# A change to a kernel

A Trainium2 kernel in raw Bass. Each change is traced through the code before it is run; then its result is given, and at the end why.

## The inputs

The reference program's inputs, by name, type and shape:

~~~text
r_dense_features: float32 [512, 128]
ids: int32 [512, 26]
tbl_0: float32 [12500, 128]
tbl_1: float32 [12500, 128]
tbl_2: float32 [1000, 128]
tbl_3: float32 [1000, 128]
tbl_4: float32 [12500, 128]
tbl_5: float32 [1000, 128]
tbl_6: float32 [1000, 128]
tbl_7: float32 [125000, 128]
tbl_8: float32 [1250, 128]
tbl_9: float32 [1000, 128]
tbl_10: float32 [1000, 128]
tbl_11: float32 [1250, 128]
tbl_12: float32 [1000, 128]
tbl_13: float32 [1000, 128]
tbl_14: float32 [1250, 128]
tbl_15: float32 [1000, 128]
tbl_16: float32 [12500, 128]
tbl_17: float32 [12500, 128]
tbl_18: float32 [1000, 128]
tbl_19: float32 [1000, 128]
tbl_20: float32 [12500, 128]
tbl_21: float32 [12500, 128]
tbl_22: float32 [1250, 128]
tbl_23: float32 [12500, 128]
tbl_24: float32 [1250, 128]
tbl_25: float32 [1000, 128]
W_top1: float32 [607, 512]
b_top1: float32 [512]
W_top2: float32 [512, 256]
b_top2: float32 [256]
W_top3: float32 [256, 1]
~~~

## The kernel

This version passes the check below.

~~~python
from contextlib import ExitStack
import concourse.bass as bass
from concourse import mybir
F32 = mybir.dt.float32
F32R = mybir.dt.float32r
I32 = mybir.dt.int32
ALU = mybir.AluOpType
ACT = mybir.ActivationFunctionType
P = 128
SLOTS = 27
PAD = 32
SPG = P // PAD
GROUPS = P // SPG
BATCH = 4
BANK = 512
GPB = 4
UNIT = 2 * GPB
SPAN = SLOTS // 2 + 1
PAIRS = SLOTS * (SLOTS - 1) // 2
PAIR_TILES = [(a, min(a + P, PAIRS)) for a in range(0, PAIRS, P)]
LOOKUPS = 7
RING = 3
AHEAD = (2,1,1,1)
def look_rows(vocabulary):
    return max(n for n in range(1, P + 1) if vocabulary % n == 0)
def pair_rows(dense_dim, order):
    def row(a, b):
        return dense_dim + a * (SLOTS - 1) - a * (a - 1) // 2 + b - a - 1
    feature = [0] + [f + 1 for f in order]
    rows = []
    for k in range(1, SPAN + 1):
        for c in range(SLOTS - 1):
            rows.append(row(*sorted(feature[s] for s in divmod(c * SLOTS + c + k, SLOTS))))
    return rows[:PAIRS]
def dlrm_tower(nc, dense, gather_ids, look_ids, gather_tables, look_tables,
               w_dense_a, w_pairs, w_dense_b, w2, columns, out):
    B, D = dense.shape
    F, L = len(gather_tables), len(look_tables)
    TILES = B // P
    N1, N2 = w2.shape
    C1, C2 = N1 // P, N2 // P
    LP = look_rows(look_tables[0].shape[0])
    LC = look_tables[0].shape[0] // LP
    BATCHES = [range(a, min(a + BATCH, F)) for a in range(0, F, BATCH)]
    NB = len(BATCHES)
    UNITS = GROUPS // UNIT
    assert D == P and L + F == SLOTS - 1
    with ExitStack() as ctx:
        def sb(name, shape, dt=F32):
            return ctx.enter_context(nc.sbuf_tensor(name, shape, dt))
        def psum(name, shape):
            return ctx.enter_context(nc.psum_tensor(name, shape, F32))
        def sem(name):
            return ctx.enter_context(nc.semaphore(name))
        ids_sb = sb("ids_sb", [P, TILES, F], I32)
        look_ids_sb = sb("look_ids_sb", [P, L, B], I32)
        look_sb = sb("look_sb", [LP, L, LC, D])
        row_of = sb("row_of", [LP, LC])
        look_hi = sb("look_hi", [LP, RING, LC, D], F32R)
        look_lo = sb("look_lo", [LP, RING, LC, D], F32R)
        one_hot = sb("one_hot", [LP, RING, LC, B], F32R)
        dense_sb = sb("dense_sb", [P, TILES, D])
        early = sb("early", [P, 1 + L, B])
        rows = sb("rows", [P, F, D])
        feats = sb("feats", [P, GROUPS, SPG, PAD])
        gram_sb = sb("gram_sb", [P, SLOTS, GROUPS])
        dots_pad = sb("dots_pad", [P, SLOTS + 1, PAD])
        dots = sb("dots", [P, (SLOTS + 1) * SLOTS])
        pairs = sb("pairs", [P, SPAN * (SLOTS - 1)])
        pairs_t = sb("pairs_t", [P, len(PAIR_TILES), P])
        h1 = sb("h1", [P, C1, P])
        h2 = sb("h2", [P, C2, P])
        y = sb("y", [1, B])
        ident = sb("ident", [P, P])
        wd_sb = sb("wd_sb", [P, 2, N1])
        wp_sb = sb("wp_sb", [P, len(PAIR_TILES), N1])
        w2_sb = sb("w2_sb", [P, C1, N2])
        columns_sb = sb("columns_sb", [P, C1 + 2 * C2])
        b1_sb, b2_sb, w3_sb = (columns_sb[:, a:b] for a, b in ((0, C1), (C1, C1 + C2), (C1 + C2, C1 + 2 * C2)))
        turn_ps = psum("turn_ps", [P, 2, BATCH, P])
        gram_ps = psum("gram_ps", [P, 2 * UNIT // GPB, BANK])
        pair_ps = psum("pair_ps", [P, BANK])
        l23_ps = psum("l23_ps", [P, BANK])
        def h1_ps(c):
            return gram_ps[:, c, 0:P]
        def h2_ps(m):
            return (pair_ps if m == 0 else l23_ps)[:, 0:P]
        assert C1 == 2 * UNIT // GPB and C2 == 2
        y_ps = l23_ps[0:1, P:2 * P]
        ids_loaded = sem("ids_loaded")
        look_ids_loaded = [sem(f"look_ids_loaded_{i}") for i in range(L)]
        dense_loaded = sem("dense_loaded")
        look_loaded = [sem(f"look_loaded_{i}") for i in range(L)]
        columns_loaded = sem("columns_loaded")
        weights_loaded = sem("weights_loaded")
        gathered = [sem(f"gathered_{f}") for f in range(F)]
        zeroed = sem("zeroed")
        ident_made = sem("ident_made")
        rows_numbered = sem("rows_numbered")
        pads_zeroed = sem("pads_zeroed")
        dense_turned = sem("dense_turned")
        dense_kept = sem("dense_kept")
        early_placed = sem("early_placed")
        hot_made = sem("hot_made")
        hi_made = sem("hi_made")
        lo_made = sem("lo_made")
        looked = sem("looked")
        look_kept = sem("look_kept")
        turned = sem("turned")
        kept = sem("kept")
        gram_done = sem("gram_done")
        drawn_dve = sem("drawn_dve")
        drawn_act = sem("drawn_act")
        dots_turned = sem("dots_turned")
        dots_packed = sem("dots_packed")
        pairs_packed = sem("pairs_packed")
        pairs_turned = sem("pairs_turned")
        pairs_kept = sem("pairs_kept")
        l1_done = sem("l1_done")
        h1_kept = sem("h1_kept")
        l2_done = sem("l2_done")
        h2_kept = sem("h2_kept")
        l3_done = sem("l3_done")
        y_kept = sem("y_kept")
        y_stored = sem("y_stored")
        def keep_batch(copy, j):
            first, n = 1 + L + BATCHES[j][0], len(BATCHES[j])
            src = turn_ps[:, j % 2, 0:n, :].rearrange("p f (s q) -> p s q f", s=SPG)
            return copy(feats[:, :, :, first:first + n].rearrange("p q s f -> p s q f"), src)
        def look_ps(i):
            return (pair_ps, l23_ps)[i % 2]
        def draw_block(copy, u, s):
            at = slice(s * PAD, (s + 1) * PAD)
            bank = (u % 2) * (UNIT // GPB)
            src = gram_ps[at, bank:bank + UNIT // GPB, 0:GPB * SPG * SLOTS].rearrange(
                "p h (l s c) -> p h l s c", l=GPB, s=SPG)[:, :, :, s, :]
            dst = gram_sb[at, :, u * UNIT:(u + 1) * UNIT].rearrange("p c (h l) -> p h l c", l=GPB)
            return copy(dst, src)
        def first_turned_after(i):
            skip = max(L - NB, 0)
            return range(max(i - skip, 0), i - skip + 1) if i < L - 1 else range(max(i - skip, 0), NB)
        block = ctx.enter_context(nc.Block())
        @block.sync
        def _(sp):
            sp.dma_start(ids_sb[:], gather_ids.rearrange("(t p) f -> p t f", p=P)).then_inc(ids_loaded, 16)
            for i in range(L):
                sp.dma_start(look_ids_sb[:, i, :], look_ids[i].partition_broadcast(P)).then_inc(look_ids_loaded[i], 16)
                sp.dma_start(look_sb[:, i, :, :].rearrange("p k d -> p (k d)"),
                             look_tables[i].rearrange("(p k) d -> p (k d)", k=LC)).then_inc(look_loaded[i], 16)
                if i == 0:
                    sp.dma_start(dense_sb[:], dense.rearrange("(t p) d -> p t d", p=P)).then_inc(dense_loaded, 16)
            sp.dma_start(wd_sb[:, 0, :], w_dense_a).then_inc(weights_loaded, 16)
            sp.dma_start(wd_sb[:, 1, :], w_dense_b).then_inc(weights_loaded, 16)
            sp.dma_start(columns_sb[:], columns).then_inc(columns_loaded, 16)
            for i, (a, b) in enumerate(PAIR_TILES):
                sp.dma_start(wp_sb[0:b - a, i, :], w_pairs[a:b, :]).then_inc(weights_loaded, 16)
            sp.dma_start(w2_sb[:], w2.rearrange("(c p) n -> p c n", p=P)).then_inc(weights_loaded, 16)
            sp.wait_ge(y_kept, TILES)
            sp.dma_start(out.rearrange("b o -> o b"), y[:]).then_inc(y_stored, 16)
            sp.wait_ge(y_stored, 16)
        WEIGHTS = 16 * (3 + len(PAIR_TILES))
        @block.gpsimd
        def _(pool):
            nc.gpsimd.memset(ident[:], 0.0).then_inc(zeroed, 1)
            nc.gpsimd.iota(row_of[:], [[1, LC]], base=0, channel_multiplier=LC,
                           allow_small_or_imprecise_dtypes=True).then_inc(rows_numbered, 1)
            pool.wait_ge(zeroed, 1)
            nc.gpsimd.affine_select(out=ident[:], in_=ident[:], compare_op=ALU.not_equal, fill=1.0, base=0,
                                    pattern=[[-1, P]], channel_multiplier=1).then_inc(ident_made, 1)
            pool.wait_ge(ids_loaded, 16)
            for t in range(TILES):
                for j, which in enumerate(BATCHES):
                    if t >= 1:
                        pool.wait_ge(turned, (t - 1) * NB + j + 1)
                    for f in which:
                        nc.gpsimd.indirect_dma_start(
                            out=rows[:, f, :], out_offset=None, in_=gather_tables[f],
                            in_offset=bass.IndirectOffsetOnAxis(ap=ids_sb[:, t, f:f + 1], axis=0)
                        ).then_inc(gathered[f], 16)
        @block.tensor
        def _(pe):
            def look_up(i):
                pe.wait_ge(hot_made, i + 1)
                pe.wait_ge(lo_made, i + 1)
                if i >= 2:
                    pe.wait_ge(look_kept, i - 1)
                for k in range(LC):
                    for part in (look_hi, look_lo):
                        last = nc.tensor.matmul(look_ps(i)[:, 0:B], part[:, i % RING, k, :],
                                                one_hot[:, i % RING, k, :], start=(k == 0 and part is look_hi),
                                                stop=(k == LC - 1 and part is look_lo))
                last.then_inc(looked, 1)
            def turn(t, j):
                if j >= 2:
                    pe.wait_ge(kept, t * NB + j - 1)
                for at, f in enumerate(BATCHES[j]):
                    pe.wait_ge(gathered[f], (t + 1) * 16)
                    last = nc.tensor.transpose(turn_ps[:, j % 2, at, :], rows[:, f, :], ident[:])
                last.then_inc(turned, 1)
            def gram(t):
                pe.wait_ge(kept, (t + 1) * NB)
                pe.wait_ge(early_placed, t + 1)
                for u in range(UNITS):
                    if u >= 2:
                        pe.wait_ge(drawn_dve, t * UNITS + u - 1)
                        pe.wait_ge(drawn_act, t * UNITS + u - 1)
                    for i in range(UNIT):
                        q = u * UNIT + i
                        at = i % GPB * SPG * SLOTS
                        dst = gram_ps[:, (u % 2) * (UNIT // GPB) + i // GPB, at:at + SPG * SLOTS]
                        last = nc.tensor.matmul(dst.rearrange("p (s c) -> p s c", s=SPG),
                                                feats[:, q, :, :].rearrange("p s c -> p (s c)"),
                                                feats[:, q, :, 0:SLOTS], start=True, stop=True)
                    last.then_inc(gram_done, 1)
            def layer1_dense(t):
                for c in range(C1):
                    drawn = t * UNITS + UNITS - 1 + c // (UNIT // GPB)
                    pe.wait_ge(drawn_dve, drawn)
                    pe.wait_ge(drawn_act, drawn)
                    for half in range(2):
                        nc.tensor.matmul(h1_ps(c), wd_sb[:, half, c * P:(c + 1) * P],
                                         early[:, 0, bass.ds(t * P, P)], start=(half == 0), stop=False)
            def turn_pairs(t):
                pe.wait_ge(pairs_packed, t + 1)
                for i, (a, b) in enumerate(PAIR_TILES):
                    last = nc.tensor.transpose(pair_ps[0:b - a, i * P:(i + 1) * P], pairs[:, a:b], ident[:])
                last.then_inc(pairs_turned, 1)
            def layer1_pairs(t):
                for c in range(C1):
                    for i, (a, b) in enumerate(PAIR_TILES):
                        pe.wait_ge(pairs_kept, t * 2 + (1 if b - a == P else 2))
                        last = nc.tensor.matmul(h1_ps(c), wp_sb[0:b - a, i, c * P:(c + 1) * P],
                                                pairs_t[0:b - a, i, :], start=False,
                                                stop=(i == len(PAIR_TILES) - 1))
                    last.then_inc(l1_done, 1)
            def layer2(t):
                for c in range(C1):
                    pe.wait_ge(h1_kept, t * C1 + c + 1)
                    for m in range(C2):
                        last = nc.tensor.matmul(h2_ps(m), w2_sb[:, c, m * P:(m + 1) * P], h1[:, c, :],
                                                start=(c == 0), stop=(c == C1 - 1))
                        if c == C1 - 1:
                            last.then_inc(l2_done, 1)
            def layer3(t):
                pe.wait_ge(h2_kept, (t + 1) * C2)
                for m in range(C2):
                    last = nc.tensor.matmul(y_ps, w3_sb[:, m:m + 1], h2[:, m, :], start=(m == 0), stop=(m == C2 - 1))
                last.then_inc(l3_done, 1)
            def tile(t, ahead):
                gram(t)
                layer1_dense(t)
                todo = list(range(NB)) if ahead else []
                for step, share in ((turn_pairs, AHEAD[0]), (layer1_pairs, AHEAD[1]), (layer2, AHEAD[2]),
                                    (layer3, AHEAD[3])):
                    for j in todo[:share]:
                        turn(t + 1, j)
                    todo = todo[share:]
                    step(t)
                for j in todo:
                    turn(t + 1, j)
            pe.wait_ge(ident_made, 1)
            pe.wait_ge(dense_loaded, 16)
            for t in range(TILES):
                last = nc.tensor.transpose(turn_ps[:, 1, t, :], dense_sb[:, t, :], ident[:])
            last.then_inc(dense_turned, 1)
            for i in range(L):
                look_up(i)
                if i == 0:
                    pe.wait_ge(dense_kept, 1)
                for j in first_turned_after(i):
                    turn(0, j)
            pe.wait_ge(weights_loaded, WEIGHTS)
            with pe.Fori(0, TILES - 1) as t:
                tile(t, True)
            tile(TILES - 1, False)
        @block.vector
        def _(dve):
            def make_hot(i):
                for k in range(LC):
                    last = nc.vector.tensor_scalar(one_hot[:, i % RING, k, :], look_ids_sb[0:LP, i, :],
                                                   row_of[:, k:k + 1], None, ALU.is_equal)
                last.then_inc(hot_made, 1)
            def tile(t):
                for u in range(UNITS):
                    dve.wait_ge(gram_done, t * UNITS + u + 1)
                    draw_block(nc.vector.tensor_copy, u, 0)
                    draw_block(nc.vector.tensor_copy, u, 1).then_inc(drawn_dve, 1)
                dve.wait_ge(drawn_dve, (t + 1) * UNITS)
                dve.wait_ge(drawn_act, (t + 1) * UNITS)
                nc.vector.transpose(dots_pad[:, 0:SLOTS, :].rearrange("p c f -> p (c f)"),
                                    gram_sb[:].rearrange("p c q -> p (c q)")).then_inc(dots_turned, 1)
                dve.wait_ge(dots_turned, t + 1)
                nc.vector.tensor_copy(dots[:].rearrange("p (c f) -> p c f", f=SLOTS),
                                      dots_pad[:, :, 0:SLOTS]).then_inc(dots_packed, 1)
                dve.wait_ge(dots_packed, t + 1)
                nc.vector.tensor_copy(pairs[:].rearrange("p (k c) -> p k c", k=SPAN),
                                      dots[:, 1:1 + (SLOTS - 1) * (SLOTS + 1)].rearrange(
                                          "p (c k) -> p k c", k=SLOTS + 1)[:, 0:SPAN, :]).then_inc(pairs_packed, 1)
                dve.wait_ge(pairs_turned, t + 1)
                whole = PAIRS // P
                nc.vector.tensor_copy(pairs_t[:, 0:whole, :],
                                      pair_ps[:, 0:whole * P].rearrange("p (i b) -> p i b", b=P)
                                      ).then_inc(pairs_kept, 1)
                rest = PAIRS - whole * P
                nc.vector.tensor_copy(pairs_t[0:rest, whole, :], pair_ps[0:rest, whole * P:(whole + 1) * P]
                                      ).then_inc(pairs_kept, 1)
                for c in range(C1):
                    dve.wait_ge(l1_done, t * C1 + c + 1)
                    nc.vector.tensor_scalar(h1[:, c, :], h1_ps(c), b1_sb[:, c:c + 1], 0.0,
                                            ALU.add, ALU.max).then_inc(h1_kept, 1)
                for m in range(C2):
                    dve.wait_ge(l2_done, t * C2 + m + 1)
                    nc.vector.tensor_scalar(h2[:, m, :], h2_ps(m), b2_sb[:, m:m + 1], 0.0,
                                            ALU.add, ALU.max).then_inc(h2_kept, 1)
                dve.wait_ge(l3_done, t + 1)
                nc.vector.tensor_copy(y[:, bass.ds(t * P, P)], y_ps).then_inc(y_kept, 1)
            nc.vector.memset(feats[:, :, :, SLOTS:PAD], 0.0).then_inc(pads_zeroed, 1)
            nc.vector.memset(dots_pad[:, SLOTS, :], 0.0).then_inc(pads_zeroed, 1)
            dve.wait_ge(pads_zeroed, 2)
            dve.wait_ge(rows_numbered, 1)
            for i in range(L):
                dve.wait_ge(look_ids_loaded[i], 16)
                if i >= RING:
                    dve.wait_ge(looked, i - RING + 1)
                make_hot(i)
                dve.wait_ge(hi_made, i + 1)
                nc.vector.tensor_tensor(look_lo[:, i % RING, :, :], look_sb[:, i, :, :],
                                        look_hi[:, i % RING, :, :].bitcast(F32), ALU.subtract).then_inc(lo_made, 1)
            dve.wait_ge(columns_loaded, 16)
            with dve.Fori(0, TILES - 1) as t:
                tile(t)
            tile(TILES - 1)
        @block.scalar
        def _(act):
            def make_hi(i):
                act.wait_ge(look_loaded[i], 16)
                if i >= RING:
                    act.wait_ge(looked, i - RING + 1)
                nc.scalar.copy(look_hi[:, i % RING, :, :], look_sb[:, i, :, :]).then_inc(hi_made, 1)
            def place_early(t):
                nc.scalar.copy(feats[:, :, :, 0:1 + L].rearrange("p q s f -> p s q f"),
                               early[:, :, bass.ds(t * P, P)].rearrange("p f (s q) -> p s q f", s=SPG)
                               ).then_inc(early_placed, 1)
            def keep(t, j):
                act.wait_ge(turned, t * NB + j + 1)
                keep_batch(nc.scalar.copy, j).then_inc(kept, 1)
            def tile(t, ahead):
                for u in range(UNITS):
                    act.wait_ge(gram_done, t * UNITS + u + 1)
                    draw_block(nc.scalar.copy, u, 2)
                    draw_block(nc.scalar.copy, u, 3).then_inc(drawn_act, 1)
                todo = list(range(NB)) if ahead else []
                if ahead:
                    place_early(t + 1)
                for j in todo:
                    keep(t + 1, j)
            make_hi(0)
            act.wait_ge(dense_turned, 1)
            nc.scalar.copy(early[:, 0, :].rearrange("p (t b) -> p t b", b=P), turn_ps[:, 1, :, :]).then_inc(dense_kept, 1)
            make_hi(1)
            for i in range(L):
                if i + 2 < L:
                    make_hi(i + 2)
                act.wait_ge(looked, i + 1)
                nc.scalar.copy(early[:, 1 + i, :], look_ps(i)[:, 0:B]).then_inc(look_kept, 1)
                for j in first_turned_after(i):
                    keep(0, j)
            act.wait_ge(dense_kept, 1)
            act.wait_ge(look_kept, L)
            place_early(0)
            with act.Fori(0, TILES - 1) as t:
                tile(t, True)
            tile(TILES - 1, False)
TABLES = SLOTS - 1
def kernel(**inputs):
    import numpy as np
    import concourse.bacc as bacc
    from concourse.bass_utils import run_bass_kernel_spmd
    w1 = np.asarray(inputs["W_top1"])
    dense = np.asarray(inputs["r_dense_features"])
    ids = np.asarray(inputs["ids"])
    B, D = dense.shape
    sizes = [inputs[f"tbl_{i}"].shape[0] for i in range(TABLES)]
    looked = [i for i in range(TABLES) if sizes[i] == min(sizes)][:LOOKUPS]
    order = looked + [i for i in range(TABLES) if i not in looked]
    arrays = {"dense": dense, "gather_ids": ids[:, order[LOOKUPS:]], "look_ids": ids[:, looked].T}
    for i in range(TABLES):
        arrays[f"tbl_{i}"] = np.asarray(inputs[f"tbl_{i}"])
    arrays["w_dense_a"] = w1[:D]
    arrays["w_pairs"] = w1[pair_rows(D, order)]
    arrays["w_dense_b"] = w1[-D:]
    arrays["w2"] = np.asarray(inputs["W_top2"])
    arrays["columns"] = np.concatenate([np.asarray(inputs[name]).reshape(-1, P).T
                                        for name in ("b_top1", "b_top2", "W_top3")], axis=1)
    arrays = {name: np.ascontiguousarray(a) for name, a in arrays.items()}
    nc = bacc.Bacc("TRN2", target_bir_lowering=False, num_devices=1)
    aps = {name: nc.dram_tensor(name, a.shape, mybir.dt.from_np(a.dtype), kind="ExternalInput").ap()
           for name, a in arrays.items()}
    out = nc.dram_tensor("out", (B, 1), F32, kind="ExternalOutput").ap()
    tables = [aps[f"tbl_{i}"] for i in order]
    dlrm_tower(nc, aps["dense"], aps["gather_ids"], aps["look_ids"], tables[LOOKUPS:], tables[:LOOKUPS],
               aps["w_dense_a"], aps["w_pairs"], aps["w_dense_b"], aps["w2"], aps["columns"], out)
    result = run_bass_kernel_spmd(nc, [arrays], core_ids=[0])
    return result.results[0]["out"]
~~~

## The check

Each version is built for the chip and then run in the instruction-level simulator with its race detector on. The run must end, and the outputs must be finite and agree with the reference within bounds. A version can fail by a data race, a semaphore race, a deadlock, NaN or inf, wrong values, a read of memory that it has not written, or a refusal by the build. The simulator fills memory that was never written with NaN and refuses most reads of bytes that still belong to an earlier tile. The race detector takes semaphore waits and drains, with what follows from them, as order. Queue order serves between TensorE's matmuls and transposes, except in the row-tile case below; on another engine it does not order a compute instruction's write after an earlier compute instruction's read, whatever the distance. It also counts as data races, when nothing orders them, two engines on one PSUM bank and 32-partition quadrant, reads included; two matmuls from different row tiles of one tiling mode into one bank and quadrant; and two Pool instructions in which different Q7 cores both read or both write the same 16 partitions, the cores being counted from each operand's start partition. A wait on an engine's compute instruction covers its earlier compute instructions. Most reads of SBUF or PSUM bytes last written under another tensor's name are refused, padding included.

## Change 1, to the kernel above

~~~diff
--- before.py
+++ after.py
@@ -20,7 +20,11 @@
 PAIR_TILES = [(a, min(a + P, PAIRS)) for a in range(0, PAIRS, P)]
 LOOKUPS = 7
 RING = 3
-AHEAD = (2,1,1,1)
+LOADED = 5
+SPAN_TILES = 2
+AHEAD = (2, 1, 1, 1)
+AHEAD_LOOKING = (0, 0, 1, 1)
+GAP_CHUNKS = (6, 5, 5)
 def look_rows(vocabulary):
     return max(n for n in range(1, P + 1) if vocabulary % n == 0)
 def pair_rows(dense_dim, order):
@@ -37,6 +41,8 @@
     B, D = dense.shape
     F, L = len(gather_tables), len(look_tables)
     TILES = B // P
+    SPANS = TILES // SPAN_TILES
+    SB = SPAN_TILES * P
     N1, N2 = w2.shape
     C1, C2 = N1 // P, N2 // P
     LP = look_rows(look_tables[0].shape[0])
@@ -54,14 +60,14 @@
             return ctx.enter_context(nc.semaphore(name))
         ids_sb = sb("ids_sb", [P, TILES, F], I32)
         look_ids_sb = sb("look_ids_sb", [P, L, B], I32)
-        look_sb = sb("look_sb", [LP, L, LC, D])
         row_of = sb("row_of", [LP, LC])
-        look_hi = sb("look_hi", [LP, RING, LC, D], F32R)
-        look_lo = sb("look_lo", [LP, RING, LC, D], F32R)
-        one_hot = sb("one_hot", [LP, RING, LC, B], F32R)
+        look_sb = sb("look_sb", [LP, LOADED, LC, D])
+        look_hi = sb("look_hi", [LP, L, LC, D], F32R)
+        look_lo = sb("look_lo", [LP, L, LC, D], F32R)
+        one_hot = sb("one_hot", [LP, RING, LC, SB], F32R)
         dense_sb = sb("dense_sb", [P, TILES, D])
         early = sb("early", [P, 1 + L, B])
-        rows = sb("rows", [P, F, D])
+        rows = sb("rows", [P, SPAN_TILES, F, D])
         feats = sb("feats", [P, GROUPS, SPG, PAD])
         gram_sb = sb("gram_sb", [P, SLOTS, GROUPS])
         dots_pad = sb("dots_pad", [P, SLOTS + 1, PAD])
@@ -80,20 +86,20 @@
         turn_ps = psum("turn_ps", [P, 2, BATCH, P])
         gram_ps = psum("gram_ps", [P, 2 * UNIT // GPB, BANK])
         pair_ps = psum("pair_ps", [P, BANK])
-        l23_ps = psum("l23_ps", [P, BANK])
+        look_ps = psum("look_ps", [P, BANK])
         def h1_ps(c):
             return gram_ps[:, c, 0:P]
         def h2_ps(m):
-            return (pair_ps if m == 0 else l23_ps)[:, 0:P]
+            return pair_ps[:, m * P:(m + 1) * P]
         assert C1 == 2 * UNIT // GPB and C2 == 2
-        y_ps = l23_ps[0:1, P:2 * P]
+        y_ps = pair_ps[0:1, C2 * P:(C2 + 1) * P]
         ids_loaded = sem("ids_loaded")
         look_ids_loaded = [sem(f"look_ids_loaded_{i}") for i in range(L)]
         dense_loaded = sem("dense_loaded")
         look_loaded = [sem(f"look_loaded_{i}") for i in range(L)]
         columns_loaded = sem("columns_loaded")
         weights_loaded = sem("weights_loaded")
-        gathered = [sem(f"gathered_{f}") for f in range(F)]
+        gathered = [[sem(f"gathered_{k}_{f}") for f in range(F)] for k in range(SPAN_TILES)]
         zeroed = sem("zeroed")
         ident_made = sem("ident_made")
         rows_numbered = sem("rows_numbered")
@@ -127,8 +133,15 @@
             first, n = 1 + L + BATCHES[j][0], len(BATCHES[j])
             src = turn_ps[:, j % 2, 0:n, :].rearrange("p f (s q) -> p s q f", s=SPG)
             return copy(feats[:, :, :, first:first + n].rearrange("p q s f -> p s q f"), src)
-        def look_ps(i):
-            return (pair_ps, l23_ps)[i % 2]
+        def first_look_ps(i):
+            return (pair_ps, look_ps)[i % 2][:, 0:SB]
+        def looked_in(k):
+            return range(k * L // SPAN_TILES, (k + 1) * L // SPAN_TILES)
+        def fill(k, looking, step):
+            shares = AHEAD_LOOKING if looking else AHEAD
+            begin = sum(shares[:step])
+            turns = range(begin, min(begin + shares[step], NB) if step < len(shares) else NB)
+            return (looked_in(k)[step:step + 1] if looking else ()), turns
         def draw_block(copy, u, s):
             at = slice(s * PAD, (s + 1) * PAD)
             bank = (u % 2) * (UNIT // GPB)
@@ -145,7 +158,9 @@
             sp.dma_start(ids_sb[:], gather_ids.rearrange("(t p) f -> p t f", p=P)).then_inc(ids_loaded, 16)
             for i in range(L):
                 sp.dma_start(look_ids_sb[:, i, :], look_ids[i].partition_broadcast(P)).then_inc(look_ids_loaded[i], 16)
-                sp.dma_start(look_sb[:, i, :, :].rearrange("p k d -> p (k d)"),
+                if i >= LOADED:
+                    sp.wait_ge(lo_made, i - LOADED + 1)
+                sp.dma_start(look_sb[:, i % LOADED, :, :].rearrange("p k d -> p (k d)"),
                              look_tables[i].rearrange("(p k) d -> p (k d)", k=LC)).then_inc(look_loaded[i], 16)
                 if i == 0:
                     sp.dma_start(dense_sb[:], dense.rearrange("(t p) d -> p t d", p=P)).then_inc(dense_loaded, 16)
@@ -170,32 +185,30 @@
             pool.wait_ge(ids_loaded, 16)
             for t in range(TILES):
                 for j, which in enumerate(BATCHES):
-                    if t >= 1:
-                        pool.wait_ge(turned, (t - 1) * NB + j + 1)
+                    if t >= SPAN_TILES:
+                        pool.wait_ge(turned, (t - SPAN_TILES) * NB + j + 1)
                     for f in which:
                         nc.gpsimd.indirect_dma_start(
-                            out=rows[:, f, :], out_offset=None, in_=gather_tables[f],
+                            out=rows[:, t % SPAN_TILES, f, :], out_offset=None, in_=gather_tables[f],
                             in_offset=bass.IndirectOffsetOnAxis(ap=ids_sb[:, t, f:f + 1], axis=0)
-                        ).then_inc(gathered[f], 16)
+                        ).then_inc(gathered[t % SPAN_TILES][f], 16)
         @block.tensor
         def _(pe):
-            def look_up(i):
-                pe.wait_ge(hot_made, i + 1)
-                pe.wait_ge(lo_made, i + 1)
-                if i >= 2:
-                    pe.wait_ge(look_kept, i - 1)
+            def look_up(n, i, dst):
+                pe.wait_ge(hot_made, n + 1)
                 for k in range(LC):
                     for part in (look_hi, look_lo):
-                        last = nc.tensor.matmul(look_ps(i)[:, 0:B], part[:, i % RING, k, :],
-                                                one_hot[:, i % RING, k, :], start=(k == 0 and part is look_hi),
+                        last = nc.tensor.matmul(dst, part[:, i, k, :], one_hot[:, i % RING, k, :],
+                                                start=(k == 0 and part is look_hi),
                                                 stop=(k == LC - 1 and part is look_lo))
                 last.then_inc(looked, 1)
-            def turn(t, j):
+            def turn(h, k, j):
+                t = h * SPAN_TILES + k
                 if j >= 2:
                     pe.wait_ge(kept, t * NB + j - 1)
                 for at, f in enumerate(BATCHES[j]):
-                    pe.wait_ge(gathered[f], (t + 1) * 16)
-                    last = nc.tensor.transpose(turn_ps[:, j % 2, at, :], rows[:, f, :], ident[:])
+                    pe.wait_ge(gathered[k][f], (h + 1) * 16)
+                    last = nc.tensor.transpose(turn_ps[:, j % 2, at, :], rows[:, k, f, :], ident[:])
                 last.then_inc(turned, 1)
             def gram(t):
                 pe.wait_ge(kept, (t + 1) * NB)
@@ -234,57 +247,78 @@
                                                 stop=(i == len(PAIR_TILES) - 1))
                     last.then_inc(l1_done, 1)
             def layer2(t):
-                for c in range(C1):
-                    pe.wait_ge(h1_kept, t * C1 + c + 1)
-                    for m in range(C2):
+                for m in range(C2):
+                    for c in range(C1):
+                        if m == 0:
+                            pe.wait_ge(h1_kept, t * C1 + c + 1)
                         last = nc.tensor.matmul(h2_ps(m), w2_sb[:, c, m * P:(m + 1) * P], h1[:, c, :],
                                                 start=(c == 0), stop=(c == C1 - 1))
-                        if c == C1 - 1:
-                            last.then_inc(l2_done, 1)
+                last.then_inc(l2_done, 1)
             def layer3(t):
                 pe.wait_ge(h2_kept, (t + 1) * C2)
                 for m in range(C2):
                     last = nc.tensor.matmul(y_ps, w3_sb[:, m:m + 1], h2[:, m, :], start=(m == 0), stop=(m == C2 - 1))
                 last.then_inc(l3_done, 1)
-            def tile(t, ahead):
+            def between(h, k, looking, step):
+                tables, turns = fill(k, looking, step)
+                for i in tables:
+                    pe.wait_ge(look_kept, (h + 1) * L + i)
+                    look_up((h + 1) * L + i, i, look_ps[:, 0:SB])
+                for j in turns:
+                    turn(h + (k + 1) // SPAN_TILES, (k + 1) % SPAN_TILES, j)
+            def tile(h, k, looking, ahead):
+                t = h * SPAN_TILES + k
                 gram(t)
                 layer1_dense(t)
-                todo = list(range(NB)) if ahead else []
-                for step, share in ((turn_pairs, AHEAD[0]), (layer1_pairs, AHEAD[1]), (layer2, AHEAD[2]),
-                                    (layer3, AHEAD[3])):
-                    for j in todo[:share]:
-                        turn(t + 1, j)
-                    todo = todo[share:]
-                    step(t)
-                for j in todo:
-                    turn(t + 1, j)
+                for step, do in enumerate((turn_pairs, layer1_pairs, layer2, layer3)):
+                    if ahead:
+                        between(h, k, looking, step)
+                    do(t)
+                if ahead:
+                    between(h, k, looking, 4)
             pe.wait_ge(ident_made, 1)
             pe.wait_ge(dense_loaded, 16)
             for t in range(TILES):
                 last = nc.tensor.transpose(turn_ps[:, 1, t, :], dense_sb[:, t, :], ident[:])
             last.then_inc(dense_turned, 1)
             for i in range(L):
-                look_up(i)
+                pe.wait_ge(lo_made, i + 1)
+                if i >= 2:
+                    pe.wait_ge(look_kept, i - 1)
+                look_up(i, i, first_look_ps(i))
                 if i == 0:
                     pe.wait_ge(dense_kept, 1)
                 for j in first_turned_after(i):
-                    turn(0, j)
+                    turn(0, 0, j)
             pe.wait_ge(weights_loaded, WEIGHTS)
-            with pe.Fori(0, TILES - 1) as t:
-                tile(t, True)
-            tile(TILES - 1, False)
+            with pe.Fori(0, SPANS - 1) as h:
+                for k in range(SPAN_TILES):
+                    tile(h, k, True, True)
+            for k in range(SPAN_TILES):
+                tile(SPANS - 1, k, False, k < SPAN_TILES - 1)
         @block.vector
         def _(dve):
-            def make_hot(i):
-                for k in range(LC):
-                    last = nc.vector.tensor_scalar(one_hot[:, i % RING, k, :], look_ids_sb[0:LP, i, :],
+            def make_hot(h, i, chunks=range(LC)):
+                for k in chunks:
+                    last = nc.vector.tensor_scalar(one_hot[:, i % RING, k, :], look_ids_sb[0:LP, i, bass.ds(h * SB, SB)],
                                                    row_of[:, k:k + 1], None, ALU.is_equal)
-                last.then_inc(hot_made, 1)
-            def tile(t):
+                    if k == LC - 1:
+                        last.then_inc(hot_made, 1)
+            def free_hot(h, i):
+                dve.wait_ge(looked, h * L + (i - RING + 1 if i >= RING else 0))
+            def tile(h, k, looking):
+                t = h * SPAN_TILES + k
+                tables = looked_in(k) if looking else ()
+                chunks = [(i, c) for i in tables[:2] for c in range(LC)]
                 for u in range(UNITS):
                     dve.wait_ge(gram_done, t * UNITS + u + 1)
                     draw_block(nc.vector.tensor_copy, u, 0)
                     draw_block(nc.vector.tensor_copy, u, 1).then_inc(drawn_dve, 1)
+                    begin = sum(GAP_CHUNKS[:u])
+                    for i, c in chunks[begin:begin + GAP_CHUNKS[u]] if u < len(GAP_CHUNKS) else ():
+                        if c == 0:
+                            free_hot(h + 1, i)
+                        make_hot(h + 1, i, [c])
                 dve.wait_ge(drawn_dve, (t + 1) * UNITS)
                 dve.wait_ge(drawn_act, (t + 1) * UNITS)
                 nc.vector.transpose(dots_pad[:, 0:SLOTS, :].rearrange("p c f -> p (c f)"),
@@ -296,6 +330,9 @@
                 nc.vector.tensor_copy(pairs[:].rearrange("p (k c) -> p k c", k=SPAN),
                                       dots[:, 1:1 + (SLOTS - 1) * (SLOTS + 1)].rearrange(
                                           "p (c k) -> p k c", k=SLOTS + 1)[:, 0:SPAN, :]).then_inc(pairs_packed, 1)
+                for i in tables[2:3]:
+                    free_hot(h + 1, i)
+                    make_hot(h + 1, i)
                 dve.wait_ge(pairs_turned, t + 1)
                 whole = PAIRS // P
                 nc.vector.tensor_copy(pairs_t[:, 0:whole, :],
@@ -308,8 +345,11 @@
                     dve.wait_ge(l1_done, t * C1 + c + 1)
                     nc.vector.tensor_scalar(h1[:, c, :], h1_ps(c), b1_sb[:, c:c + 1], 0.0,
                                             ALU.add, ALU.max).then_inc(h1_kept, 1)
+                for i in tables[3:]:
+                    free_hot(h + 1, i)
+                    make_hot(h + 1, i)
+                dve.wait_ge(l2_done, t + 1)
                 for m in range(C2):
-                    dve.wait_ge(l2_done, t * C2 + m + 1)
                     nc.vector.tensor_scalar(h2[:, m, :], h2_ps(m), b2_sb[:, m:m + 1], 0.0,
                                             ALU.add, ALU.max).then_inc(h2_kept, 1)
                 dve.wait_ge(l3_done, t + 1)
@@ -321,22 +361,22 @@
             for i in range(L):
                 dve.wait_ge(look_ids_loaded[i], 16)
                 if i >= RING:
-                    dve.wait_ge(looked, i - RING + 1)
-                make_hot(i)
+                    free_hot(0, i)
+                make_hot(0, i)
                 dve.wait_ge(hi_made, i + 1)
-                nc.vector.tensor_tensor(look_lo[:, i % RING, :, :], look_sb[:, i, :, :],
-                                        look_hi[:, i % RING, :, :].bitcast(F32), ALU.subtract).then_inc(lo_made, 1)
+                nc.vector.tensor_tensor(look_lo[:, i, :, :], look_sb[:, i % LOADED, :, :],
+                                        look_hi[:, i, :, :].bitcast(F32), ALU.subtract).then_inc(lo_made, 1)
             dve.wait_ge(columns_loaded, 16)
-            with dve.Fori(0, TILES - 1) as t:
-                tile(t)
-            tile(TILES - 1)
+            with dve.Fori(0, SPANS - 1) as h:
+                for k in range(SPAN_TILES):
+                    tile(h, k, True)
+            for k in range(SPAN_TILES):
+                tile(SPANS - 1, k, False)
         @block.scalar
         def _(act):
             def make_hi(i):
                 act.wait_ge(look_loaded[i], 16)
-                if i >= RING:
-                    act.wait_ge(looked, i - RING + 1)
-                nc.scalar.copy(look_hi[:, i % RING, :, :], look_sb[:, i, :, :]).then_inc(hi_made, 1)
+                nc.scalar.copy(look_hi[:, i, :, :], look_sb[:, i % LOADED, :, :]).then_inc(hi_made, 1)
             def place_early(t):
                 nc.scalar.copy(feats[:, :, :, 0:1 + L].rearrange("p q s f -> p s q f"),
                                early[:, :, bass.ds(t * P, P)].rearrange("p f (s q) -> p s q f", s=SPG)
@@ -344,16 +384,29 @@
             def keep(t, j):
                 act.wait_ge(turned, t * NB + j + 1)
                 keep_batch(nc.scalar.copy, j).then_inc(kept, 1)
-            def tile(t, ahead):
+            def keep_look(h, i, src):
+                act.wait_ge(looked, h * L + i + 1)
+                nc.scalar.copy(early[:, 1 + i, bass.ds(h * SB, SB)], src).then_inc(look_kept, 1)
+            def tile(h, k, looking, ahead):
+                t = h * SPAN_TILES + k
                 for u in range(UNITS):
                     act.wait_ge(gram_done, t * UNITS + u + 1)
                     draw_block(nc.scalar.copy, u, 2)
                     draw_block(nc.scalar.copy, u, 3).then_inc(drawn_act, 1)
-                todo = list(range(NB)) if ahead else []
-                if ahead:
+                if not ahead:
+                    return
+                last_tile = looking and k == SPAN_TILES - 1
+                if not last_tile:
                     place_early(t + 1)
-                for j in todo:
-                    keep(t + 1, j)
+                for step in range(5):
+                    tables, turns = fill(k, looking, step)
+                    for i in tables:
+                        keep_look(h + 1, i, look_ps[:, 0:SB])
+                    if last_tile and step == 3:
+                        act.wait_ge(look_kept, (h + 2) * L)
+                        place_early(t + 1)
+                    for j in turns:
+                        keep(t + 1, j)
             make_hi(0)
             act.wait_ge(dense_turned, 1)
             nc.scalar.copy(early[:, 0, :].rearrange("p (t b) -> p t b", b=P), turn_ps[:, 1, :, :]).then_inc(dense_kept, 1)
@@ -361,16 +414,17 @@
             for i in range(L):
                 if i + 2 < L:
                     make_hi(i + 2)
-                act.wait_ge(looked, i + 1)
-                nc.scalar.copy(early[:, 1 + i, :], look_ps(i)[:, 0:B]).then_inc(look_kept, 1)
+                keep_look(0, i, first_look_ps(i))
                 for j in first_turned_after(i):
                     keep(0, j)
             act.wait_ge(dense_kept, 1)
             act.wait_ge(look_kept, L)
             place_early(0)
-            with act.Fori(0, TILES - 1) as t:
-                tile(t, True)
-            tile(TILES - 1, False)
+            with act.Fori(0, SPANS - 1) as h:
+                for k in range(SPAN_TILES):
+                    tile(h, k, True, True)
+            for k in range(SPAN_TILES):
+                tile(SPANS - 1, k, False, k < SPAN_TILES - 1)
 TABLES = SLOTS - 1
 def kernel(**inputs):
     import numpy as np
~~~

### Trace

1. The hunks in diff order.
 - Constants: `LOADED`, `SPAN_TILES = 2`, `AHEAD_LOOKING`, `GAP_CHUNKS`; then `SPANS`, `SB`.
 - SBUF: `look_sb` becomes a ring of 5, `look_hi`/`look_lo` hold all L tables, `one_hot` has SB columns, `rows` is doubled.
 - PSUM: `l23_ps` becomes `look_ps`; `h2_ps` and `y_ps` all move into `pair_ps`.
 - Semaphores: `gathered` is split by tile parity.
 - Helpers: `first_look_ps`, `looked_in`, `fill`.
 - Sync: a wait on `lo_made` before the load of table 5 on.
 - Pool: gathers run two tiles ahead.
 - Tensor: `look_up`, `turn`, `layer2`, `between`, `tile`; the loop runs over spans.
 - Vector: `make_hot` by chunks, `free_hot`, one `l2_done` wait.
 - Scalar: `keep_look`, a deferred `place_early`, loss of the `looked` wait in `make_hi`.

2. Sizes. The copy of `turn_ps[:, 1, :, :]` into `early[:, 0, :]` fixes TILES = 4, so B = 512, SB = 256 and SPANS = 2. F = 19, L = 7, NB = 5, UNITS = 4, C1 = 4, C2 = 2. `GAP_CHUNKS` sums to 16 = 2 × 8, which fits LC = 8 (LP = 125 for 1000 rows).

3. SBUF space per partition with LC = 8. `ids` 304, `look_ids` 14336, `row_of` 32, `look_sb` 20480, `look_hi` 28672, `look_lo` 28672, `one_hot` 24576: 117072. `dense` 2048, `early` 16384, `rows` 19456, `feats` 16384: 171344. `gram_sb` 3456, `dots_pad` 3584, `dots` 3024, `pairs` 1456, `pairs_t` 1536: 184400. `h1` 2048, `h2` 1024, `y` 2048, `ident` 512, weights 4096 + 6144 + 4096, `columns` 32: 204400. The Trainium skill on SBUF gives about 208 KiB usable, 212992 bytes, so about 8.4 KiB stays free. PSUM: 2 + 4 + 1 + 1 = 8 banks. There are 38 gather semaphores, and in all fewer than the 256 on the core, of which some are reserved.

4. Table load ring. Does the load of table 5 overwrite slot 0 under a reader? `sp.wait_ge(lo_made, i - LOADED + 1)` waits for 1. The subtract that makes it reads slot 0 itself and follows `dve.wait_ge(hi_made, 1)`, so ScalarE's read is covered too. Could it hang? `lo_made` 1 needs only ids 0 and table 0, both issued earlier; `make_hi(5)` sits after the keep of table 2, and nothing before it needs table 5. Closed.

5. `make_hi` lost its `looked` wait, but `look_hi[:, i]` is written once. The later lookups read `look_hi`/`look_lo` without a `lo_made` wait; PE has already waited for `lo_made` 7 in its prologue, which covers `hi_made`.

6. First lookups. `first_look_ps` alternates `pair_ps` and `look_ps`, 256 columns each; `look_kept >= i - 1` precedes reuse for i ≥ 2. `keep_look(0, i, ...)` fills `early[:, 1+i, 0:256]`. `place_early(0)` reads columns 0:128 after `look_kept` 7.

7. Hot ring. Is a slot rewritten while PE reads it? For (h+1, i) = (1, 0), `free_hot` waits for `looked >= 7`, so all first-span lookups are over; likewise i = 1, 2. For (1, 3) it waits for 8, the lookup of table 0 in slot 0; (1, 4) waits for 9, (1, 5) for 10, (1, 6) for 11. Each is exactly the previous user of the slot.

8. Chunks in DVE `tile(0, 0)`: u = 0 makes chunks 0–5 of table 0; u = 1 makes 6, 7 and table 1's 0–2; u = 2 makes 3–7. `hot_made` becomes 8, then 9; the increment is on chunk 7 alone and covers the earlier ones. Table 2 follows `pairs_packed` and makes 10. In `tile(0, 1)` tables 3, 4 give 11, 12, table 5 gives 13, and table 6, after the four h1 writes, gives 14.

9. Does PE meet those in an order without a cycle? Tile 0:
 - Step 0: `look_kept` 7, `hot_made` 8, then `turn_pairs`.
 - Step 1: `look_kept` 8, `hot_made` 9, then `layer1_pairs`.
 - Step 2: `look_kept` 9, `hot_made` 10, turn batch 0, then `layer2`.
 DVE makes table 2 before waiting for `pairs_turned`, so step 2 is not held by a later DVE wait. Tile 1, step 3 wants `look_kept` 13 and `hot_made` 14; DVE makes table 6 before `dve.wait_ge(l2_done, ...)`, needing only `looked` 11 from step 0. No cycle.

10. ACT order against PE. `fill` gives both the same lists: looking turns are none, none, {0}, {1}, {2,3,4}; plain ones {0,1}, {2}, {3}, {4}, none. In tile 1 ACT keeps table 3, 4, 5 with batch 0, then table 6, waits for `(0+2)*7 = 14`, runs `place_early(2)`, then batch 1. PE's step 3 looks up table 6 before turning batch 1. Batch 2's `kept >= 2*5 + 1 = 11` comes from batch 0 of tile 2, kept in step 2. Matches.

11. `early` overlap. `keep_look(1, i)` writes columns 256:512. `place_early(1)` reads 128:256, and PE reads row 0 only. `place_early(2)` follows `look_kept` 14; `place_early(3)` reads 384:512 behind the same wait. `feats` is overwritten only after ACT has seen all four `gram_done` of the tile. `gram(2)` waits for `early_placed` 3 and `kept` 15.

12. Gathers. Tile 2 batch j writes `rows[:, 0]` after `turned >= j + 1`, the turn of tile 0; tile 3 after `turned >= 5 + j + 1`. `turn(1, 0, j)` waits for `gathered[0][f] >= 32`, `turn(0, 1, j)` for `gathered[1][f] >= 16`. Each semaphore has one gather in flight at a time, as the Trainium skill on DMA asks. Up to 38 gathers may be queued instead of 19; the skill names the descriptor carveout but gives no count that forbids this.

13. One bank for pairs, h2 and y. Could `h2_ps(1)`'s start destroy `h2_ps(0)`? The Trainium skill on PSUM says `first_mm` clears bits over the whole bank, not data. The loops were swapped, so m = 0 finishes its four matmuls before m = 1 starts, and m = 0 accumulates no more.
 Is there a bank collision with VectorE? `layer2` follows `pairs_kept` t*2+2 in `layer1_pairs`. DVE reads h2 only after the single `l2_done`, on the last m = 1 matmul. `layer3` waits for both `h2_kept`. DVE copies y after `l3_done`. The next PE write there is `turn_pairs(t+1)` behind `pairs_packed` t+2, which DVE issues after the y copy, and a wait covers earlier instructions. First-phase reads of `pair_ps` by ACT end at `look_kept` 7, awaited in tile 0 step 0. During h2 reads PE writes only `look_ps` and `turn_ps`.

14. h1 banks: `layer1_dense` leaves groups open in `gram_ps`, while lookups and turns use other banks. With m = 0 `layer2` waits for all four `h1_kept`, so `gram(t+1)` does not overlap the h1 reads. `turn_ps` slots 0 and 1 are free at batches 0 and 1, since `gram(t)` awaited all `kept`.

15. Loop ends: `Fori(0, 1)` has one trip, tiles 0 and 1; the tail runs tiles 2 and 3 with h = 1. Final counts: `turned` 20, `kept` 20, `early_placed` 4, `l2_done` 4, `y_kept` 4; SP waits for 4. Slices reach (0+1)*256 + 256 = 512, inside B.

16. Weighing. No fault was found. The riskiest new access is the sharing of `pair_ps` by h2 and y, closed by the loop order in `layer2`, the single `l2_done` and the `pairs_packed` wait. The remaining doubts are the exact SBUF limit and the gather queue depth. The forecast is a pass.

Verdict before the run: it passes the check (chance of passing: 88 in 100).

### Result

The version passed the check.

## Why change 1 passed

A near version failed with a semaphore race:

~~~text
SemaphoreRace: PE (I-392) waits for semaphore $118 gathered_0 >= 16, which can be met by Pool (I-91) (incremented it to 16) and also by Pool (I-148) (incremented it to 32): on hardware the wait may pass after either.
~~~

From that version to this one:

~~~diff
--- before.py
+++ after.py
@@ -100,5 +100,5 @@
         columns_loaded = sem("columns_loaded")
         weights_loaded = sem("weights_loaded")
-        gathered = [sem(f"gathered_{f}") for f in range(F)]
+        gathered = [[sem(f"gathered_{k}_{f}") for f in range(F)] for k in range(SPAN_TILES)]
         zeroed = sem("zeroed")
         ident_made = sem("ident_made")
@@ -192,5 +192,5 @@
                             out=rows[:, t % SPAN_TILES, f, :], out_offset=None, in_=gather_tables[f],
                             in_offset=bass.IndirectOffsetOnAxis(ap=ids_sb[:, t, f:f + 1], axis=0)
-                        ).then_inc(gathered[f], 16)
+                        ).then_inc(gathered[t % SPAN_TILES][f], 16)
         @block.tensor
         def _(pe):
@@ -203,9 +203,10 @@
                                                 stop=(k == LC - 1 and part is look_lo))
                 last.then_inc(looked, 1)
-            def turn(t, k, j):
+            def turn(h, k, j):
+                t = h * SPAN_TILES + k
                 if j >= 2:
                     pe.wait_ge(kept, t * NB + j - 1)
                 for at, f in enumerate(BATCHES[j]):
-                    pe.wait_ge(gathered[f], (t + 1) * 16)
+                    pe.wait_ge(gathered[k][f], (h + 1) * 16)
                     last = nc.tensor.transpose(turn_ps[:, j % 2, at, :], rows[:, k, f, :], ident[:])
                 last.then_inc(turned, 1)
@@ -259,5 +260,5 @@
                     last = nc.tensor.matmul(y_ps, w3_sb[:, m:m + 1], h2[:, m, :], start=(m == 0), stop=(m == C2 - 1))
                 last.then_inc(l3_done, 1)
-            def between(h, t, k, looking, step):
+            def between(h, k, looking, step):
                 tables, turns = fill(k, looking, step)
                 for i in tables:
@@ -265,5 +266,5 @@
                     look_up((h + 1) * L + i, i, look_ps[:, 0:SB])
                 for j in turns:
-                    turn(t + 1, (k + 1) % SPAN_TILES, j)
+                    turn(h + (k + 1) // SPAN_TILES, (k + 1) % SPAN_TILES, j)
             def tile(h, k, looking, ahead):
                 t = h * SPAN_TILES + k
@@ -272,8 +273,8 @@
                 for step, do in enumerate((turn_pairs, layer1_pairs, layer2, layer3)):
                     if ahead:
-                        between(h, t, k, looking, step)
+                        between(h, k, looking, step)
                     do(t)
                 if ahead:
-                    between(h, t, k, looking, 4)
+                    between(h, k, looking, 4)
             pe.wait_ge(ident_made, 1)
             pe.wait_ge(dense_loaded, 16)
~~~

The easiest place to break is the gather semaphore. Doubling `rows` lets Pool run two tiles ahead: `if t >= SPAN_TILES` means that tile 1's gathers wait for no `turned`. With one `gathered[f]` per table, tiles 0 and 1 both increment the same semaphore. In the near version, PE's wait for `gathered_0` >= 16 could then be met by Pool's increment to 16 or by the one to 32, as the message says.

The Trainium skill on DMA gives the chip's side of the rule: two DMAs in flight must not share a semaphore when a wait counts only the earlier one, because engine completions of the later one can fill the count early. Not run on a chip.

Here `.then_inc(gathered[t % SPAN_TILES][f], 16)` splits the counts by tile parity, and PE waits for `gathered[k][f]` >= `(h + 1) * 16`. The next gather on the same semaphore is two tiles later, behind `pool.wait_ge(turned, (t - SPAN_TILES) * NB + j + 1)`. That `turned` follows PE's wait on the earlier gather. In the kernel before the change, `(t - 1) * NB + j + 1` did the same for one buffer.

The other risk is h2 and y sharing `pair_ps`. Finishing m = 0 before m = 1, with one `l2_done` at the end, keeps sums and VectorE reads safe.

The trace in hindsight. The forecast was right. Step 12 decided it: it gave waits of 32 and 16 on split semaphores and one gather in flight on each.

Step 4 is false in "needs only ids 0 and table 0": DVE also waits for `pads_zeroed` 2 and `rows_numbered` 1 first. Neither depends on SP, so the conclusion stands.

Step 9 is false in "needing only `looked` 11": the place of table 6 also needs `l1_done` 8, from `layer1_pairs(1)`, issued before PE's step 3. No cycle follows.

The SBUF sum recounts to 204400 bytes. The pass settles that the build found room and that the run, which has 76 gathers in all and lets up to 38 be queued, ended in the simulator. It settles nothing about queue depth on a chip.

To carry over. When a gather destination gets a second buffer and the issuer's wait is relaxed to match, check that no completion semaphore has a DMA in flight that a wait for an earlier one does not count. The next increment must be ordered behind that wait or behind the increments that it counts.
